# A change to a kernel

A Trainium2 kernel in raw Bass. Each change is traced through the code before it is run; then its result is given, and at the end why.

## The inputs

From the reference program:

~~~python
kernel_name = 'mk_lm_tower_d1_tok_ids1024_r4_5d1fcb'
~~~

The reference program's inputs, by name, type and shape:

~~~text
x: int32 [16, 128]
L0_tok_embedding: float32 [8000, 256]
L0_attn_ln_w: float32 [256]
L0_attn_ln_b: float32 [256]
L0_attn_W_in: float32 [1024, 256]
L0_attn_conv_w: float32 [512, 4]
L0_attn_conv_b: float32 [512]
L0_attn_W_xproj: float32 [48, 512]
L0_attn_W_dt: float32 [512, 16]
L0_attn_b_dt: float32 [512]
L0_attn_A_log: float32 [512, 16]
L0_attn_Dskip: float32 [512]
L0_attn_W_out: float32 [256, 512]
L0_ffn_router_w: float32 [8, 256]
L0_ffn_w1: float32 [8, 1024, 256]
L0_ffn_b1: float32 [8, 1024]
L0_ffn_w2: float32 [8, 256, 1024]
L0_ffn_b2: float32 [8, 256]
~~~

## The kernel

This version passes the check below. Parts that the changes do not touch are left out, as marked.

~~~python
from contextlib import ExitStack
import concourse.bass as bass
from concourse import mybir
ALU = mybir.AluOpType
ACT = mybir.ActivationFunctionType
F32 = mybir.dt.float32
F32R = mybir.dt.float32r
I32 = mybir.dt.int32
U32 = mybir.dt.uint32
AX_X = mybir.AxisListType.X
class Chain:
    def __init__(self, eng, sem):
        self.eng, self.sem, self.base, self.local = eng, sem, 0, 0
    def then(self, ins):
        ins.then_inc(self.sem, 1)
        self.local += 1
    def settle(self):
        self.eng.wait_ge(self.sem, self.base + self.local)
    def enter(self, turn, per_turn):
        self.start, self.per_turn = self.base + self.local, per_turn
        self.base, self.local = self.start + turn * per_turn, 0
    def leave(self, turns):
        assert self.local == self.per_turn, (self.local, self.per_turn)
        self.base, self.local = self.start + turns * self.per_turn, 0
def tower_kernel(nc, ids, emb_w, ln_w, ln_b, w_in, conv_w, conv_b, w_xp, w_dt, b_dt, a_log, d_skip,
                 w_out, w_router, w1, b1, w2, b2, out):
    P = 128
    VOCAB, C = emb_w.shape
    L, SEQS = ids.shape
    NTOK = SEQS * L
    DI = w_out.shape[0]
    NS = a_log.shape[1]
    R = w_dt.shape[0]
    PR = w_xp.shape[1]
    TAPS = conv_w.shape[1]
    E, _, H = w1.shape
    KC, ND, KH = C // P, DI // P, H // P
    GT = 4
    NG = SEQS // GT
    GW = GT * L
    TOPK = 2
    TILES = (TOPK * NTOK + E * (P - 1)) // P
    BANK = 512
    HB = H // BANK
    EPS = 1e-5
    A_LOG_MAX = 84.0
    CSL = 4
    ASL = 2
    NR = 2
    NT = ND - NR
    LOADS = 13
    HALF = 64
    HIGH = -(1 << 12)
    assert L == P and PR == R + 2 * NS and TILES % 2 == 1 and ND == CSL == GT and GW == BANK
    c_dram = nc.dram_tensor("c_rows", [NG * NS, GW], F32).ap()
    x2_dram = nc.dram_tensor("expert_in", [NTOK, C], F32).ap()
    sum_dram = nc.dram_tensor("sums", [NTOK + P, C], F32).ap()
    ctx = ExitStack()
    with ctx:
        def sb(name, shape, dt=F32):
            return ctx.enter_context(nc.sbuf_tensor(name, shape, dt))
        def sem(name):
            return ctx.enter_context(nc.semaphore(name))
        ident = sb("ident", [P, P])
        before = sb("before", [P, P])
        ones = sb("ones", [P, P])
        iota_p = sb("iota_p", [P, P])
# ... lines 68 to 97 left out
        router_sb = sb("router_sb", [P, KC, E])
        xt = sb("xt", [P, 2, C])
        xT = sb("xT", [P, KC * P])
        hact = sb("hact", [P, H])
        hT = sb("hT", [P, KH * P])
        yt = sb("yt", [P, 2, C])
        proj_hl = sb("proj_hl", [P, NG, GW], F32R)
        pick_b = sb("pick_b", [P, NS], F32R)
        warm = sb("warm", [P, 1])
        zero_row = sb("zero_row", [P, C])
        WORDS = 160 * 256
        arena = sb("arena", [P, WORDS])
        at = [0]
        def carve(*shape):
            size = 1
            for n in shape:
                size *= n
            v = arena[:, at[0]:at[0] + size]
            at[0] += size
            assert at[0] <= WORDS, at
            if len(shape) == 2:
                v = v.rearrange("p (a b) -> p a b", b=shape[1])
            elif len(shape) == 3:
                v = v.rearrange("p (a b c) -> p a b c", b=shape[1], c=shape[2])
            return v
        xconv = carve(NG, ND, GW)
        zgate = carve(NG, ND, GW)
        dt_sb = carve(NG, ND, GW)
        wxp_sb = carve(ND, P)
        wdt_sb = carve(DI)
# ... lines 128 to 131 left out
        convb_sb = carve(ND)
        bdt_sb = carve(ND)
        a_sb = carve(ND, NS)
        dskip_sb = carve(ND)
        bT = carve(GT, NG * NS)
        dtu = carve(ND, GW)
        x1tmp = carve(2, C)
        x2 = carve(GT, C)
        x1 = x2
        front_at = at[0]
        win_sb = carve(KC, 2 * DI)
        xnT = carve(KC, GW)
        conv_acc = carve(ND, GW)
        sp_e = carve(ND, GW)
        sp_t = dtu
        sp_r = carve(ND, GW)
        at[0] = front_at
        h_buf = carve(ND, GW)
        dbu = carve(NR, GW)
        decay = carve(ASL, GW)
        g_buf = carve(ND, GW)
        c_bc = carve(CSL, GW)
        yg = carve(ND, GW)
        x2T = hact[:, :]
        proj_hi = yt[:, :, :].rearrange("p k c -> p (k c)")
        dtuT = hT[:, :].rearrange("p (j c) -> p j c", j=GT)
        wT = [v[:, :, :] for v in (xt, yt)]
        assert NT * P == C and GT == 4
        projT = xt[:, :, :].rearrange("p k c -> p (k c)")
        xn4 = hact[:, :].rearrange("p (j c) -> p j c", c=C)
        xnT = hT[:, :].rearrange("p (c t) -> p c t", t=GW)
        assert GT * KC * P == H
        at[0] = 0
        w1_sb = carve(E, KC, H)
        w2_sb = carve(E, KH, C)
        assert KC * H == KH * C == ND * GW and E == 2 * NG
        b1_bc = carve(E, H)
        b2_bc = h_res[:, 0:E, :]
        W2_EARLY = 2
        at[0] = E * KC * H + W2_EARLY * KH * C
        hot_b = carve(TOPK * SEQS, P)
        to_add = carve(TOPK * SEQS, 3, TILES)
        top8 = carve(SEQS, 8)
        idx8 = carve(SEQS, 8).bitcast(U32)
        ex = carve(SEQS, E)
        ssum = carve(SEQS)
# ... lines 178 to 202 left out
        psum = [ctx.enter_context(nc.psum_tensor(f"bank{b}", [P, BANK], F32)) for b in range(8)]
        y_ps, dbt_ps, b_ps, o_ps = psum[0:ND], psum[4:4 + NT], psum[6], psum[7]
        rank_ps, count_ps, order_ps = psum[3], psum[4], psum[5]
        up_ps, turn_ps, xturn_ps, down_ps = psum[0:2], psum[2:4], psum[6], psum[7]
        names = """ids_in weights_in setup_done ids_clean rows_clear a_bounded a_exp a_neg
            var1_ready rstd1_ready var2_ready rstd2_ready xn_ready xnT_ready in_ready step_ready
            conv_started conv_done xconv_ready zgate_ready proj_ready c_stored step_read step_logged dt_ready dt2_ready split_ready c_kept b_turned bT_ready
            dtu_turned dtuT_ready wT_ready wT_used dbt_ready
            pool_turns dve_turns act_turns dtu_ready decay_ready b_ready dbu_ready scan_ready g_ready g_used y_ready y_read yg_ready mix_ready
            h2_ready var3_ready rstd3_ready x2_ready x2_stored h2_stored x2_turned x2T_ready logits_ready
            logits_read mixer_done shifted expo_ready hot_ready ranks_ready order_ready onehots_ready lists_ready warmed
# ... lines 214 to 221 left out
        def bc(ap, axis, *shape):
            return ap.unsqueeze(axis).broadcast_to([P, *shape])
        def seqs(ap):
            return ap.rearrange("p (s t) -> p s t", t=L)
        MIX0, MIX1, TURN0, TURN1, TURN2 = 2, 4, 8, 10, 12
        xz_ps, turned_ps, proj_ps = psum[0:ND], psum[ND:ND + KC], psum[6]
        step_ps = [psum[7], psum[4], psum[5], psum[6]]
        bturn_ps = psum[6]
        X_AT, Z_AT, IN, STEP = KC, KC + ND, KC + 2 * ND, 1 + ND
        block = ctx.enter_context(nc.Block())
        @block.sync
        def _(sp):
# ... lines 234 to 253 left out
            with sp.Fori(0, NG) as g:
                sp.wait_ge(s["proj_ready"], g + 1)
                sp.dma_start(c_dram[bass.ts(g, NS), :], projT[R + NS:PR, :]).then_inc(s["c_stored"], 16)
                sp.wait_ge(s["c_stored"], g * 16 + 16)
                sp.sem_inc(s["c_kept"], 1)
# ... lines 259 to 261 left out
            def load_c(q, k):
                sp.dma_start(c_bc[:, k, :], c_dram[bass.ds(q, 1), :].broadcast_to([P, GW])).then_inc(c_in[k], 16)
            for k in range(CSL):
                load_c(k, k)
            def next_c(m, k):
                q = m * CSL + k
                sp.wait_ge(s["g_ready"], ND + ND * (q - CSL + 1))
                load_c(q, k)
            def load_w1(e):
                sp.dma_start(w1_sb[:, e, :, :], w1[e].rearrange("(k p) h -> p k h", p=P)).then_inc(e_in[e], 16)
            def load_w2(e):
                sp.dma_start(w2_sb[:, e, :, :], w2[e].rearrange("(k p) c -> p k c", p=P)).then_inc(e_in[e], 16)
            MG = NS // CSL
# ... lines 275 to 310 left out
        def _(pool):
# ... lines 312 to 330 left out
            def gather(g):
                for i in range(g * GT, g * GT + GT):
                    nc.gpsimd.indirect_dma_start(
                        out=h_res[:, i, :], out_offset=None, in_=emb_w,
                        in_offset=bass.IndirectOffsetOnAxis(ap=id_u[:, i:i + 1], axis=0)).then_inc(emb_in[min(g, 2)], 16)
            def inputs(g):
                pool.wait_ge(s["var1_ready"], g + 1)
                nc.gpsimd.tensor_tensor(rstdf[:, :], varf[:, :], power[:, 0:GT], ALU.pow).then_inc(s["rstd1_ready"], 1)
                pool.wait_ge(s["var2_ready"], g + 1)
                nc.gpsimd.tensor_tensor(rstdg[:, :], varg[:, :], power[:, 0:GT], ALU.pow).then_inc(s["rstd2_ready"], 1)
            def past():
                pool.sem_inc(s["pool_turns"], 1)
            def steps(g):
                for d in range(ND // 2):
                    k = d
                    pool.wait_ge(s["step_logged"], g * ND + d + 1)
                    past()
                    chain.then(nc.gpsimd.tensor_scalar(sp_t[:, k, :], sp_e[:, d, :], 1.0, -1.0, ALU.add, ALU.add))
                    chain.settle()
                    past()
                    chain.then(nc.gpsimd.tensor_tensor(sp_t[:, k, :], sp_e[:, d, :], sp_t[:, k, :], ALU.subtract))
                    chain.settle()
                    past()
                    chain.then(nc.gpsimd.tensor_tensor(sp_t[:, k, :], sp_t[:, k, :], dt_sb[:, g, d, :], ALU.add))
                    chain.settle()
                    past()
                    nc.gpsimd.tensor_tensor(dt_sb[:, g, d, :], sp_t[:, k, :], sp_r[:, d, :],
                                            ALU.add).then_inc(s["dt_ready"], 1)
# ... lines 359 to 370 left out
            steps(NG - 1)
            pool.sem_inc(s["g_ready"], ND)
            def products(m):
                for k in range(CSL):
                    for d in range(ND):
                        u = (m * CSL + k) * ND + d
                        if d == 0:
                            pool.wait_ge(c_in[k], 16 * m + 16)
                        pool.wait_ge(s["scan_ready"], ASL + u + 1)
                        pool.wait_ge(s["g_used"], u + 1)
                        nc.gpsimd.tensor_tensor(g_buf[:, d, :], h_buf[:, d, :], c_bc[:, k, :],
                                                ALU.mult).then_inc(s["g_ready"], 1)
            def root(g):
                pool.wait_ge(s["var3_ready"], g + 1)
                nc.gpsimd.tensor_tensor(rstdh[:, :], varh[:, :], power[:, 0:GT], ALU.pow).then_inc(s["rstd3_ready"], 1)
            MG = NS // CSL
# ... lines 387 to 395 left out
            def load_x(i, k, turned=True):
                pool.wait_ge(s["from_ready"], i + 1)
                if turned:
                    pool.wait_ge(s["xt_turned"], i - 1)
                past()
                nc.gpsimd.indirect_dma_start(
                    out=xt[:, k, :], out_offset=None, in_=x2_dram,
                    in_offset=bass.IndirectOffsetOnAxis(ap=from_u[k][:, :], axis=0)).then_inc(x_in[k], 16)
            def add_y(i, k, first=False):
                pool.wait_ge(s["to_ready"], i + 1)
                pool.wait_ge(s["yt_ready"], i + 2)
                if not first:
                    pool.wait_ge(s["yt_added"], 16 * i)
                    pool.sem_inc(s["yt_free"], 1)
                past()
                nc.gpsimd.indirect_dma_start(
                    out=sum_dram, out_offset=bass.IndirectOffsetOnAxis(ap=to_u[k][:, :], axis=0),
                    in_=yt[:, k, :], in_offset=None, compute_op=ALU.add).then_inc(s["yt_added"], 16)
            pool.wait_ge(s["x2_stored"], 16 * NG)
            load_x(0, 0, False)
# ... lines 416 to 419 left out
            load_x(3, 1)
            add_y(0, 0, True)
            with pool.Fori(0, (TILES - 5) // 2) as m:
                for k in range(2):
                    load_x(2 * m + k + 4, k)
                    add_y(2 * m + k + 1, 1 - k)
            for i in range(TILES - 4, TILES):
                if i + 3 < TILES:
                    load_x(i + 3, (i + 3) % 2)
                add_y(i, i % 2)
        @block.scalar
        def _(act):
            chain = Chain(act, s["act_chain"])
            for ahead in ("logits_read", "xconv_ready", "step_read", "hT0_ready", "xT_ready"):
                act.sem_inc(s[ahead], 1)
            act.wait_ge(s["a_bounded"], 1)
            nc.scalar.activation(a_sb, a_sb, ACT.Exp).then_inc(s["a_exp"], 1)
            act.wait_ge(s["weights_in"], 16 * LOADS)
            def store_post(g):
                act.wait_ge(s["h2_ready"], g * GT + GT)
                act.dma_start(sum_dram[bass.ts(g, GW), :].rearrange("(j p) c -> p j c", p=P),
                              h_res[:, bass.ts(g, GT), :]).then_inc(s["h2_stored"], 16)
                act.wait_ge(s["x2_ready"], g * GT + GT)
                act.dma_start(x2_dram[bass.ts(g, GW), :].rearrange("(j p) c -> p j c", p=P),
                              x2).then_inc(s["x2_stored"], 16)
            def turned(g):
                for c in range(KC):
                    act.wait_ge(s["in_ready"], g * IN + c + 1)
                    nc.scalar.activation(xnT[:, c, :], turned_ps[c][:, :], ACT.Identity,
                                         bias=lnb_sb[:, c:c + 1], scale=lnw_sb[:, c:c + 1]).then_inc(s["xnT_ready"], 1)
            def conv_starts(g):
                for d in range(ND):
                    if not (isinstance(g, int) and g == 0):
                        act.wait_ge(s["xconv_ready"], 1 + (g - 1) * ND + d + 1)
                    act.wait_ge(s["in_ready"], g * IN + X_AT + d + 1)
                    nc.scalar.activation(conv_acc[:, d, :], xz_ps[d][:, :], ACT.Identity,
                                         bias=convb_sb[:, d:d + 1],
                                         scale=convw_sb[:, d, TAPS - 1:TAPS]).then_inc(s["conv_started"], 1)
            def conv_outs(g):
                for d in range(ND):
                    act.wait_ge(s["conv_done"], g * ND + d + 1)
                    nc.scalar.activation(xconv[:, g, d, :], conv_acc[:, d, :],
                                         ACT.Silu).then_inc(s["xconv_ready"], 1)
            def gates(g):
                for d in range(ND):
                    act.wait_ge(s["in_ready"], g * IN + Z_AT + d + 1)
                    nc.scalar.activation(zgate[:, g, d, :], xz_ps[d][:, :],
                                         ACT.Silu).then_inc(s["zgate_ready"], 1)
            def projected(g):
                act.wait_ge(s["step_ready"], g * STEP + 1)
                act.wait_ge(s["split_ready"], 1 + 2 * g)
                act.wait_ge(s["c_kept"], 1 + g)
                nc.scalar.activation(projT, proj_ps[:, :], ACT.Copy).then_inc(s["proj_ready"], 1)
            def step_inputs(g):
                act.wait_ge(s["dt_ready"], 1 + g * (ND // 2))
                act.wait_ge(s["dt2_ready"], 1 + g * (ND // 2))
                for d in range(ND):
                    act.wait_ge(s["step_ready"], g * STEP + d + 2)
                    chain.then(nc.scalar.activation(sp_e[:, d, :], step_ps[d][:, :], ACT.Abs,
                                                    bias=bdt_sb[:, d:d + 1]))
                    nc.scalar.activation(sp_r[:, d, :], step_ps[d][:, :], ACT.Relu,
                                         bias=bdt_sb[:, d:d + 1]).then_inc(s["step_read"], 1)
            def steps(g):
                chain.settle()
                chain.then(nc.scalar.activation(sp_e, sp_e, ACT.Exp, scale=-1.0))
                chain.settle()
                for d in range(ND):
                    nc.scalar.activation(dt_sb[:, g, d, :], sp_e[:, d, :], ACT.Ln,
                                         bias=1.0).then_inc(s["step_logged"], 1)
            turned(0)
            conv_starts(0)
            conv_outs(0)
            gates(0)
            with act.Fori(1, NG) as g:
                chain.enter(g - 1, ND + 1)
                turned(g)
                projected(g - 1)
                conv_starts(g)
                step_inputs(g - 1)
                conv_outs(g)
                steps(g - 1)
                gates(g)
                chain.leave(NG - 1)
            projected(NG - 1)
            step_inputs(NG - 1)
            steps(NG - 1)
            act.wait_ge(s["a_neg"], 1)
            nc.scalar.activation(warm[:, :], a_sb[:, 0, 0:1], ACT.Exp).then_inc(s["warmed"], 1)
            act.wait_ge(s["dt_ready"], 1 + NG * ND // 2)
            act.wait_ge(s["dt2_ready"], 1 + NG * ND // 2)
            act.wait_ge(s["bT_ready"], NG)
            act.wait_ge(s["c_kept"], 1 + NG)
            act.wait_ge(s["split_ready"], 1 + 2 * NG)
            def past():
                act.sem_inc(s["act_turns"], 1)
            def inputs_turned(g):
                for b in range(NT):
                    act.wait_ge(s["dtu_turned"], g * NT + b + 1)
                    nc.scalar.activation(dtuT[:, :, bass.ts(b, P)],
                                         dbt_ps[b][:, :].rearrange("p (j c) -> p j c", j=GT),
                                         ACT.Copy).then_inc(s["dtuT_ready"], 1)
            def with_b(q, half):
                if half == 0:
                    act.wait_ge(s["wT_used"], 1 + q)
                for j in range(2):
                    nc.scalar.activation(wT[half][:, j, :], dtuT[:, 2 * half + j, :], ACT.Copy,
                                         scale=bT[:, 2 * half + j, bass.ds(q, 1)]).then_inc(s["wT_ready"], 1)
            def decay_of(g, n, d):
                act.wait_ge(s["scan_ready"], (g * NS + n) * ND + d + 1)
                if isinstance(n, int):
                    past()
                nc.scalar.activation(seqs(decay[:, d % ASL, :])[:, :, 1:L], seqs(dt_sb[:, g, d, :])[:, :, 1:L],
                                     ACT.Exp, scale=a_sb[:, d, bass.ds(n, 1)]).then_inc(s["decay_ready"], 1)
            def first_decays(g):
                decay_of(g, 0, 0)
                decay_of(g, 0, 1)
                inputs_turned(g)
                act.wait_ge(s["dtuT_ready"], g * NT + NT)
                with_b(g * NS, 0)
                with_b(g * NS, 1)
                decay_of(g, 0, 2)
                decay_of(g, 0, 3)
            def decays(g, n0, n1):
                with act.Fori(n0, n1) as n:
                    for d in range(ND):
                        if d < 2:
                            with_b(g * NS + n, d)
                        decay_of(g, n, d)
            def x2T_copy(g, half):
                act.wait_ge(s["x2_turned"], 2 * g + half + 1)
                nc.scalar.activation(x2T[:, bass.ts(half, BANK)], o_ps[:, :], ACT.Copy).then_inc(s["x2T_ready"], 1)
            def logits_copy(g):
                act.wait_ge(s["logits_ready"], g + 1)
                past()
                nc.scalar.activation(lg[:, bass.ts(g, GT), :], o_ps[:, 0:GT * E].rearrange("p (i e) -> p i e", e=E),
                                     ACT.Copy).then_inc(s["logits_read"], 1)
            first_decays(0)
            decays(0, 1, NS)
# ... lines 558 to 573 left out
            def xT_copy(i):
                act.wait_ge(s["xt_turned"], i + 1)
                nc.scalar.activation(xT[:, :], xturn_ps[:, 0:KC * P], ACT.Copy).then_inc(s["xT_ready"], 1)
            def gelu(i):
                for b in range(HB):
                    act.wait_ge(s["biased"], HB * i + b + 1)
                    nc.scalar.activation(hact[:, bass.ts(b, BANK)], up_ps[b][:, :],
                                         ACT.Gelu_apprx_tanh).then_inc(s["hact_ready"], 1)
            def hT_copy(i):
                act.wait_ge(s["hid_turned"], 2 * i + 1)
                nc.scalar.activation(hT[:, 0:BANK], turn_ps[0][:, :], ACT.Copy).then_inc(s["hT0_ready"], 1)
            xT_copy(0)
            gelu(0)
# ... lines 587 to 595 left out
        def _(dve):
            chain = Chain(dve, s["dve_chain"])
            for ahead in ("dbu_ready", "yg_ready", "hT1_ready", "yt_ready", "dt2_ready",
                          "split_ready"):
                dve.sem_inc(s[ahead], 1)
            dve.wait_ge(s["ids_in"], 16)
            chain.then(nc.vector.tensor_copy(id_f[:, :], id_raw[:, :]))
# ... lines 603 to 612 left out
            dve.wait_ge(s["weights_in"], 16 * LOADS)
            nc.vector.tensor_scalar(a_sb, a_sb, A_LOG_MAX, None, ALU.min).then_inc(s["a_bounded"], 1)
            chain.settle()
            dve.wait_ge(s["a_exp"], 1)
            nc.vector.tensor_scalar(a_sb, a_sb, -1.0, None, ALU.mult).then_inc(s["a_neg"], 1)
            def first_norm(dst, i):
                return nc.vector.tensor_scalar(dst, h_res[:, bass.ds(i, 1), :], mean1[:, bass.ds(i, 1)],
                                               rstd1[:, bass.ds(i, 1)], ALU.subtract, ALU.mult)
            def past():
                dve.sem_inc(s["dve_turns"], 1)
            def variances(g, mv, var, ready):
                past()
                for j in range(GT):
                    chain.then(nc.vector.bn_aggr(mv[:, j, :], st[:, j, :]))
                chain.settle()
                nc.vector.tensor_scalar(var[:, :], mv[:, :, 1], EPS, None, ALU.add).then_inc(s[ready], 1)
            def first_norms(g):
                if not (isinstance(g, int) and g == 0):
                    dve.wait_ge(s["xn_ready"], g * GT)
                for j in range(GT):
                    i = g * GT + j
                    chain.then(nc.vector.tensor_scalar(h_res[:, bass.ds(i, 1), :], h_res[:, bass.ds(i, 1), :],
                                                       id_ok[:, bass.ds(i, 1)], None, ALU.mult))
                chain.settle()
                past()
                for j in range(GT):
                    chain.then(nc.vector.bn_stats(st[:, j, :], h_res[:, bass.ds(g * GT + j, 1), :]))
# ... lines 640 to 642 left out
                for j in range(GT):
                    chain.then(nc.vector.tensor_scalar(x1[:, j, :], h_res[:, bass.ds(g * GT + j, 1), :], mvf[:, j, 0:1],
                                                       rstdf[:, j:j + 1], ALU.subtract, ALU.mult))
                chain.then(nc.vector.tensor_scalar(mean1[:, bass.ts(g, GT)], mvf[:, :, 0], 1.0, None, ALU.mult))
                chain.then(nc.vector.tensor_scalar(rstd1[:, bass.ts(g, GT)], rstdf[:, :], 1.0, None, ALU.mult))
                chain.settle()
                past()
                for j in range(GT):
                    chain.then(nc.vector.bn_stats(st[:, j, :], x1[:, j, :]))
                chain.settle()
                variances(g, mvg, varg, "var2_ready")
            def second_norms(g):
                if not (isinstance(g, int) and g == 0):
                    dve.wait_ge(s["in_ready"], (g - 1) * IN + KC)
                dve.wait_ge(s["rstd2_ready"], g + 1)
                for j in range(GT):
                    nc.vector.tensor_scalar(xn4[:, j, :], x1[:, j, :], mvg[:, j, 0:1], rstdg[:, j:j + 1],
                                            ALU.subtract, ALU.mult).then_inc(s["xn_ready"], 1)
            def convs(g):
                for back in range(1, TAPS):
                    for d in range(ND):
# ... lines 664 to 670 left out
                        if back < TAPS - 1:
                            chain.then(ins)
                        else:
                            ins.then_inc(s["conv_done"], 1)
                    if back < TAPS - 1:
                        chain.settle()
            def split(g):
                dve.wait_ge(s["proj_ready"], g + 1)
                dve.wait_ge(s["split_ready"], 1 + 2 * g)
                past()
                chain.then(nc.vector.tensor_scalar(proj_hi.bitcast(I32), projT.bitcast(I32), HIGH, None,
                                                   ALU.bitwise_and))
                chain.settle()
                past()
                nc.vector.tensor_scalar(proj_hl[0:HALF, g, :], proj_hi[0:HALF, :], 1.0, None,
                                        ALU.mult).then_inc(s["split_ready"], 1)
                nc.vector.tensor_tensor(proj_hl[HALF:P, g, :], projT[HALF:P, :], proj_hi[HALF:P, :],
                                        ALU.subtract).then_inc(s["split_ready"], 1)
                dve.wait_ge(s["b_turned"], g + 1)
                past()
                nc.vector.tensor_scalar(bT[:, :, bass.ts(g, NS)],
                                        bturn_ps[:, :].rearrange("p (j r) -> p j r", r=P)[:, :, R:R + NS],
                                        1.0, None, ALU.mult).then_inc(s["bT_ready"], 1)
            def steps(g):
                for d in range(ND // 2, ND):
                    dve.wait_ge(s["step_logged"], g * ND + d + 1)
                    chain.then(nc.vector.tensor_scalar(sp_t[:, d, :], sp_e[:, d, :], 1.0, -1.0, ALU.add, ALU.add))
                chain.settle()
                for d in range(ND // 2, ND):
                    chain.then(nc.vector.tensor_tensor(sp_t[:, d, :], sp_e[:, d, :], sp_t[:, d, :], ALU.subtract))
                chain.settle()
                for d in range(ND // 2, ND):
                    chain.then(nc.vector.tensor_tensor(sp_t[:, d, :], sp_t[:, d, :], dt_sb[:, g, d, :], ALU.add))
                chain.settle()
                for d in range(ND // 2, ND):
                    nc.vector.tensor_tensor(dt_sb[:, g, d, :], sp_t[:, d, :], sp_r[:, d, :],
                                            ALU.add).then_inc(s["dt2_ready"], 1)
            dve.wait_ge(emb_in[0], 16 * GT)
            first_norms(0)
            second_norms(0)
            dve.wait_ge(emb_in[1], 16 * GT)
# ... lines 712 to 726 left out
            split(NG - 1)
            steps(NG - 1)
            dve.wait_ge(s["dt_ready"], 1 + NG * ND // 2)
            dve.wait_ge(s["dt2_ready"], 1 + NG * ND // 2)
            for k in range(ASL):
                nc.vector.memset(seqs(decay[:, k, :])[:, :, 0:1], 0.0).then_inc(s["scan_ready"], 1)
            def inputs(g, turned):
                if turned and not (isinstance(g, int) and g == 0):
                    dve.wait_ge(s["dtu_turned"], g * NT)
                for d in range(NR, ND) if turned else range(NR):
                    nc.vector.tensor_tensor(dtu[:, d, :], dt_sb[:, g, d, :], xconv[:, g, d, :],
                                            ALU.mult).then_inc(s["dtu_ready"], 1)
            def step(g, n, between=None):
                q = g * NS + n
                def input_of(d):
                    if d == 0:
                        dve.wait_ge(s["dtu_ready"], g * ND + ND)
                        dve.wait_ge(s["b_ready"], q + 1)
                    nc.vector.tensor_tensor(dbu[:, d, :], dtu[:, d, :], b_ps[:, :], ALU.mult
                                            ).then_inc(s["dbu_ready"], 1)
                def scan_of(d):
                    u = q * ND + d
                    dve.wait_ge(s["decay_ready"], u + 1)
                    if d < NR:
                        dve.wait_ge(s["dbu_ready"], 1 + q * NR + d + 1)
                    else:
                        dve.wait_ge(s["dbt_ready"], q * NT + d - NR + 1)
                    dve.wait_ge(s["g_ready"], u + 1)
                    source = dbu[:, d, :] if d < NR else dbt_ps[d - NR][:, :]
                    nc.vector.tensor_tensor_scan(h_buf[:, d, :], decay[:, d % ASL, :], source, 0.0,
                                                 ALU.mult, ALU.add).then_inc(s["scan_ready"], 1)
                for d in range(NR):
                    input_of(d)
                for d in range(ND):
                    if d == NR and between:
                        between()
                    scan_of(d)
            def with_skip(g):
                for d in range(ND):
                    dve.wait_ge(s["y_ready"], g * ND + d + 1)
                    nc.vector.scalar_tensor_tensor(
                        out=yg[:, d, :], in0=xconv[:, g, d, :], scalar=dskip_sb[:, d:d + 1], in1=y_ps[d][:, :],
                        op0=ALU.mult, op1=ALU.add).then_inc(s["y_read"], 1)
            def gated(g, half):
                for d in (2 * half, 2 * half + 1):
                    dve.wait_ge(s["y_read"], g * ND + d + 1)
                    nc.vector.tensor_tensor(yg[:, d, :], yg[:, d, :], zgate[:, g, d, :],
                                            ALU.mult).then_inc(s["yg_ready"], 1)
            def residual(g, half):
                for j in (2 * half, 2 * half + 1):
                    chain.then(first_norm(x1tmp[:, j % 2, :], g * GT + j))
                chain.settle()
                for j in (2 * half, 2 * half + 1):
                    i = g * GT + j
                    chain.then(nc.vector.tensor_tensor(h_res[:, bass.ds(i, 1), :], h_res[:, bass.ds(i, 1), :],
                                                       x1tmp[:, j % 2:j % 2 + 1, :], ALU.add))
            def mixed(g, half):
                chain.settle()
                dve.wait_ge(s["mix_ready"], 2 * g + half + 1)
                for j in (2 * half, 2 * half + 1):
                    i = g * GT + j
                    nc.vector.tensor_tensor(h_res[:, bass.ds(i, 1), :], h_res[:, bass.ds(i, 1), :],
                                            o_ps[:, bass.ts(j % 2, C)].unsqueeze(1), ALU.add
                                            ).then_inc(s["h2_ready"], 1)
                dve.wait_ge(s["h2_ready"], g * GT + 2 * half + 2)
                past()
                for j in (2 * half, 2 * half + 1):
                    chain.then(nc.vector.bn_stats(st[:, j, :], h_res[:, bass.ds(g * GT + j, 1), :]))
                chain.settle()
            def third_norm(g):
                if not (isinstance(g, int) and g == 0):
                    dve.wait_ge(s["x2_stored"], g * 16)
                    dve.wait_ge(s["x2_turned"], g * 2)
                dve.wait_ge(s["rstd3_ready"], g + 1)
                for j in range(GT):
                    nc.vector.tensor_scalar(x2[:, j, :], h_res[:, bass.ds(g * GT + j, 1), :], mvh[:, j, 0:1],
                                            rstdh[:, j:j + 1], ALU.subtract, ALU.mult).then_inc(s["x2_ready"], 1)
# ... lines 804 to 835 left out
            with_skip(NG - 1)
            for half in range(2):
                gated(NG - 1, half)
            for half in range(2):
                residual(NG - 1, half)
                mixed(NG - 1, half)
            dve.sem_inc(s["mixer_done"], 1)
            variances(NG - 1, mvh, varh, "var3_ready")
            third_norm(NG - 1)
# ... lines 845 to 951 left out
            def from_index(i, k):
                nc.vector.tensor_scalar(from_u[k][:, :], from_t[:, bass.ds(i, 1)], 1.0, None,
                                        ALU.mult).then_inc(s["from_ready"], 1)
            def bias_up(i):
                e = dve.value_load(tile_e[0:1, bass.ds(i, 1)], min_val=0, max_val=E - 1)
                for b in range(HB):
                    dve.wait_ge(s["up_ready"], HB * i + b + 1)
                    nc.vector.tensor_tensor(up_ps[b][:, :], up_ps[b][:, :],
                                            b1_bc[:, bass.ds(e, 1), bass.ts(b, BANK)], ALU.add
                                            ).then_inc(s["biased"], 1)
            def hT_copy(i):
                dve.wait_ge(s["hid_turned"], 2 * i + 2)
                nc.vector.tensor_copy(hT[:, BANK:2 * BANK], turn_ps[1][:, :]).then_inc(s["hT1_ready"], 1)
            def weigh(i, k, chained):
                e = dve.value_load(tile_e[0:1, bass.ds(i, 1)], min_val=0, max_val=E - 1)
                dve.wait_ge(s["yt_free"], i + 1)
                nc.vector.tensor_scalar(to_u[k][:, :], to_t[:, bass.ds(i, 1)], 1.0, None,
                                        ALU.mult).then_inc(s["to_ready"], 1)
                dve.wait_ge(s["down_ready"], i + 1)
                chained.then(nc.vector.tensor_tensor(yt[:, k, :], down_ps[:, 0:C], b2_bc[:, bass.ds(e, 1), :], ALU.add))
                chained.settle()
                nc.vector.tensor_scalar(yt[:, k, :], yt[:, k, :], gate_t[:, bass.ds(i, 1)], None,
                                        ALU.mult).then_inc(s["yt_ready"], 1)
# ... lines 975 to 990 left out
            for i in range(TILES - 3, TILES):
# ... lines 992 to 994 left out
                weigh(i, i % 2, chain)
        @block.tensor
        def _(pe):
            def mm(dst, lhsT, rhs, first=True, last=True):
                return nc.tensor.matmul(dst, lhsT, rhs, start=first, stop=last)
            pe.wait_ge(s["setup_done"], 3)
            pe.wait_ge(s["rows_clear"], 3)
            pe.wait_ge(s["weights_in"], 16 * LOADS)
            def turn_rows(g):
                if not (isinstance(g, int) and g == 0):
                    pe.wait_ge(s["step_read"], 1 + (g - 1) * ND)
                pe.wait_ge(s["xn_ready"], g * GT + GT)
                for c in range(KC):
                    for j in range(GT):
                        ins = nc.tensor.transpose(turned_ps[c][:, bass.ts(j, P)], xn4[:, j, bass.ts(c, P)], ident[:, :])
                    ins.then_inc(s["in_ready"], 1)
            def inputs(g, gate):
                for d in range(ND):
                    if gate:
                        pe.wait_ge(s["conv_done"], g * ND + d + 1)
                    elif not (isinstance(g, int) and g == 0):
                        pe.wait_ge(s["zgate_ready"], (g - 1) * ND + d + 1)
                    if d == 0 and not gate:
                        pe.wait_ge(s["xnT_ready"], g * KC + KC)
                    for c in range(KC):
                        ins = mm(xz_ps[d][:, :], win_sb[:, c, bass.ts(ND * gate + d, P)], xnT[:, c, :],
                                 c == 0, c == KC - 1)
                    ins.then_inc(s["in_ready"], 1)
            def project(g):
                pe.wait_ge(s["xconv_ready"], 1 + g * ND + ND)
                pe.wait_ge(s["step_read"], 1 + g * ND)
                for d in range(ND):
                    ins = mm(proj_ps[:, :], wxp_sb[:, d, :], xconv[:, g, d, :], d == 0, d == ND - 1)
                ins.then_inc(s["step_ready"], 1)
            def steps(g):
                pe.wait_ge(s["proj_ready"], g + 1)
                for j in range(GT):
                    ins = nc.tensor.transpose(bturn_ps[:, bass.ts(j, P)], projT[:, bass.ts(j, P)], ident[:, :])
                ins.then_inc(s["b_turned"], 1)
                for d in range(ND):
                    if d == ND - 1:
                        pe.wait_ge(s["bT_ready"], g + 1)
                    mm(step_ps[d][:, :], wdt_sb[0:R, bass.ts(d, P)], projT[0:R, :]
                       ).then_inc(s["step_ready"], 1)
            turn_rows(0)
# ... lines 1040 to 1048 left out
            steps(NG - 1)
            pe.sem_inc(s["wT_used"], 1)
            pe.sem_inc(s["g_used"], ND)
            pe.wait_ge(s["dt_ready"], 1 + NG * ND // 2)
            pe.wait_ge(s["dt2_ready"], 1 + NG * ND // 2)
            pe.wait_ge(s["split_ready"], 1 + 2 * NG)
            def b_row(g, n):
                pe.wait_ge(s["dbu_ready"], 1 + (g * NS + n) * NR)
                mm(b_ps[:, :], pick_b[:, n:n + 1].broadcast_to([P, P]),
                   proj_hl[:, g, :]).then_inc(s["b_ready"], 1)
            def turn_inputs(g):
                pe.wait_ge(s["dtu_ready"], g * ND + NT)
                pe.wait_ge(s["scan_ready"], ASL + g * NS * ND)
                for b in range(NT):
                    for j in range(GT):
                        ins = nc.tensor.transpose(dbt_ps[b][:, bass.ts(j, P)], dtu[:, NR + b, bass.ts(j, P)],
                                                  ident[:, :])
                    ins.then_inc(s["dtu_turned"], 1)
            def turn_back(q, b):
                pe.wait_ge(s["wT_ready"], GT * q + GT)
                pe.wait_ge(s["scan_ready"], ASL + (q - 1) * ND + NR + b + 1)
                for j in range(GT):
                    ins = nc.tensor.transpose(dbt_ps[b][:, bass.ts(j, P)], wT[j // 2][:, j % 2, bass.ts(b, P)],
                                              ident[:, :])
                ins.then_inc(s["dbt_ready"], 1)
                if b == NT - 1:
                    pe.wait_ge(s["dbt_ready"], q * NT + NT)
                    pe.sem_inc(s["wT_used"], 1)
            def y_add(g, n, turned=True):
                for d in range(ND):
                    if turned and d >= NR:
                        turn_back(g * NS + n + 1, d - NR)
                    if n == 0 and not (isinstance(g, int) and g == 0):
                        pe.wait_ge(s["y_read"], (g - 1) * ND + d + 1)
                    pe.wait_ge(s["g_ready"], ND + (g * NS + n) * ND + d + 1)
                    mm(y_ps[d][:, :], ident[:, :], g_buf[:, d, :], n == 0, n == NS - 1).then_inc(s["g_used"], 1)
            def y_tell(g):
                for d in range(ND):
                    pe.wait_ge(s["g_used"], ND + (g * NS + NS - 1) * ND + d + 1)
                    pe.sem_inc(s["y_ready"], 1)
            def mix(g, half):
                if half == 0:
                    pe.wait_ge(s["yg_ready"], 1 + g * ND + ND)
                    pe.wait_ge(s["logits_read"], 1 + g)
                else:
                    pe.wait_ge(s["h2_ready"], g * GT + 2)
                for j in (2 * half, 2 * half + 1):
                    for d in range(ND):
                        ins = mm(o_ps[:, bass.ts(j % 2, C)], yg[:, d, bass.ts(j, P)], wout_sb[:, d, :],
                                 d == 0, d == ND - 1)
                ins.then_inc(s["mix_ready"], 1)
            def turn(g, half):
                if half == 0:
                    pe.wait_ge(s["x2_ready"], g * GT + GT)
                else:
                    pe.wait_ge(s["x2T_ready"], 2 * g + 1)
                for j in (2 * half, 2 * half + 1):
                    for c in range(KC):
                        ins = nc.tensor.transpose(o_ps[:, bass.ts((j % 2) * KC + c, P)], x2[:, j, bass.ts(c, P)],
                                                  ident[:, :])
                ins.then_inc(s["x2_turned"], 1)
            def logits(g):
                pe.wait_ge(s["x2T_ready"], 2 * g + 2)
                for j in range(GT):
                    for c in range(KC):
                        ins = mm(o_ps[:, bass.ts(j, E)], x2T[:, bass.ts(j * KC + c, P)], router_sb[:, c, :],
                                 c == 0, c == KC - 1)
                ins.then_inc(s["logits_ready"], 1)
            def scan_group(g, post, last=False):
                turn_inputs(g)
                for b in range(NT):
                    turn_back(g * NS, b)
                for n in range(NS):
# ... lines 1122 to 1125 left out
                    y_add(g, n, n + 1 < NS)
                    if post and n == MIX0:
                        mix(g - 1, 0)
                    if post and n == MIX1:
                        mix(g - 1, 1)
                    if post and n == TURN0:
                        turn(g - 1, 0)
                    if post and n == TURN1:
                        turn(g - 1, 1)
                    if post and n == TURN2:
                        logits(g - 1)
                y_tell(g)
# ... lines 1138 to 1156 left out
            def turn_x(i, k, m):
                pe.wait_ge(x_in[k], 16 * m + 16)
                pe.wait_ge(s["xT_ready"], 1 + i)
                for c in range(KC):
                    ins = nc.tensor.transpose(xturn_ps[:, bass.ts(c, P)], xt[:, k, bass.ts(c, P)], ident[:, :])
                ins.then_inc(s["xt_turned"], 1)
            def up(i):
                e = pe.value_load(tile_e[0:1, bass.ds(i, 1)], min_val=0, max_val=E - 1)
                pe.wait_ge(s["experts_ready"], e + 1)
                pe.wait_ge(s["xT_ready"], 1 + i + 1)
                for b in range(HB):
                    for c in range(KC):
                        ins = mm(up_ps[b][:, :], xT[:, bass.ts(c, P)],
                                 w1_sb[:, bass.ds(e, 1), c, bass.ts(b, BANK)], c == 0, c == KC - 1)
                    ins.then_inc(s["up_ready"], 1)
            def turn_h(i):
                for b in range(2):
                    pe.wait_ge(s["hact_ready"], HB * i + b + 1)
                    pe.wait_ge(s[("hT0_ready", "hT1_ready")[b]], 1 + i)
                    for j in range(4):
                        ins = nc.tensor.transpose(turn_ps[b][:, bass.ts(j, P)], hact[:, bass.ts(4 * b + j, P)],
                                                  ident[:, :])
                    ins.then_inc(s["hid_turned"], 1)
            def down(i):
                e = pe.value_load(tile_e[0:1, bass.ds(i, 1)], min_val=0, max_val=E - 1)
                pe.wait_ge(s["yt_ready"], 1 + i)
                pe.wait_ge(s["hT0_ready"], 1 + i + 1)
                pe.wait_ge(s["hT1_ready"], 1 + i + 1)
                for h in range(KH):
                    ins = mm(down_ps[:, 0:C], hT[:, bass.ts(h, P)], w2_sb[:, bass.ds(e, 1), h, :],
                             h == 0, h == KH - 1)
                ins.then_inc(s["down_ready"], 1)
# ... lines 1189 to 1205 left out
def kernel(x, L0_tok_embedding, L0_attn_ln_w, L0_attn_ln_b, L0_attn_W_in, L0_attn_conv_w, L0_attn_conv_b,
# ... lines 1207 to 1221 left out
    for name, a in given.items():
        a = _np.ascontiguousarray(a)
        arrays[f"in_{name}"] = a
        args.append(nc.dram_tensor(f"in_{name}", a.shape, _mybir.dt.from_np(a.dtype), kind="ExternalInput").ap())
    seqs, length = x.shape
    shape = (seqs, length, L0_tok_embedding.shape[1])
    args.append(nc.dram_tensor("out", shape, _mybir.dt.float32, kind="ExternalOutput").ap())
# ... lines 1229 to 1232 left out
~~~

## The check

Each version is built for the chip and then run in the instruction-level simulator with its race detector on. The run must end, and the outputs must be finite and agree with the reference within bounds. A version can fail by a data race, a semaphore race, a deadlock, NaN or inf, wrong values, a read of memory that it has not written, or a refusal by the build. The simulator fills memory that was never written with NaN and refuses most reads of bytes that still belong to an earlier tile.

## Change 1, to the kernel above

~~~diff
--- before.py
+++ after.py
@@ -46,7 +46,7 @@
     A_LOG_MAX = 84.0
     CSL = 4
     ASL = 2
-    NR = 2
+    NR = 3
     NT = ND - NR
     LOADS = 13
     HALF = 64
@@ -147,16 +147,17 @@
         sp_r = carve(ND, GW)
         at[0] = front_at
         h_buf = carve(ND, GW)
-        dbu = carve(NR, GW)
+        dbu2 = carve(2, GW)
         decay = carve(ASL, GW)
         g_buf = carve(ND, GW)
         c_bc = carve(CSL, GW)
         yg = carve(ND, GW)
         x2T = hact[:, :]
         proj_hi = yt[:, :, :].rearrange("p k c -> p (k c)")
-        dtuT = hT[:, :].rearrange("p (j c) -> p j c", j=GT)
-        wT = [v[:, :, :] for v in (xt, yt)]
-        assert NT * P == C and GT == 4
+        dtuT = hT[:, 0:GT * NT * P].rearrange("p (j c) -> p j c", j=GT)
+        wT = xt[:, :, :].rearrange("p k c -> p (k c)").rearrange("p (j c) -> p j c", j=GT)
+        dbu = [dbu2[:, 0, :], dbu2[:, 1, :], yt[:, :, :].rearrange("p k c -> p (k c)")]
+        assert GT * NT * P == 2 * C == GW and len(dbu) == NR and GT == 4
         projT = xt[:, :, :].rearrange("p k c -> p (k c)")
         xn4 = hact[:, :].rearrange("p (j c) -> p j c", c=C)
         xnT = hT[:, :].rearrange("p (c t) -> p c t", t=GW)
@@ -435,6 +436,8 @@
             act.wait_ge(s["a_bounded"], 1)
             nc.scalar.activation(a_sb, a_sb, ACT.Exp).then_inc(s["a_exp"], 1)
             act.wait_ge(s["weights_in"], 16 * LOADS)
+            def past():
+                act.sem_inc(s["act_turns"], 1)
             def store_post(g):
                 act.wait_ge(s["h2_ready"], g * GT + GT)
                 act.dma_start(sum_dram[bass.ts(g, GW), :].rearrange("(j p) c -> p j c", p=P),
@@ -473,6 +476,11 @@
             def step_inputs(g):
                 act.wait_ge(s["dt_ready"], 1 + g * (ND // 2))
                 act.wait_ge(s["dt2_ready"], 1 + g * (ND // 2))
+                act.wait_ge(s["b_turned"], g + 1)
+                past()
+                nc.scalar.activation(bT[:, :, bass.ts(g, NS)],
+                                     bturn_ps[:, :].rearrange("p (j r) -> p j r", r=P)[:, :, R:R + NS],
+                                     ACT.Copy).then_inc(s["bT_ready"], 1)
                 for d in range(ND):
                     act.wait_ge(s["step_ready"], g * STEP + d + 2)
                     chain.then(nc.scalar.activation(sp_e[:, d, :], step_ps[d][:, :], ACT.Abs,
@@ -510,8 +518,6 @@
             act.wait_ge(s["bT_ready"], NG)
             act.wait_ge(s["c_kept"], 1 + NG)
             act.wait_ge(s["split_ready"], 1 + 2 * NG)
-            def past():
-                act.sem_inc(s["act_turns"], 1)
             def inputs_turned(g):
                 for b in range(NT):
                     act.wait_ge(s["dtu_turned"], g * NT + b + 1)
@@ -522,7 +528,7 @@
                 if half == 0:
                     act.wait_ge(s["wT_used"], 1 + q)
                 for j in range(2):
-                    nc.scalar.activation(wT[half][:, j, :], dtuT[:, 2 * half + j, :], ACT.Copy,
+                    nc.scalar.activation(wT[:, 2 * half + j, :], dtuT[:, 2 * half + j, :], ACT.Copy,
                                          scale=bT[:, 2 * half + j, bass.ds(q, 1)]).then_inc(s["wT_ready"], 1)
             def decay_of(g, n, d):
                 act.wait_ge(s["scan_ready"], (g * NS + n) * ND + d + 1)
@@ -686,11 +692,6 @@
                                         ALU.mult).then_inc(s["split_ready"], 1)
                 nc.vector.tensor_tensor(proj_hl[HALF:P, g, :], projT[HALF:P, :], proj_hi[HALF:P, :],
                                         ALU.subtract).then_inc(s["split_ready"], 1)
-                dve.wait_ge(s["b_turned"], g + 1)
-                past()
-                nc.vector.tensor_scalar(bT[:, :, bass.ts(g, NS)],
-                                        bturn_ps[:, :].rearrange("p (j r) -> p j r", r=P)[:, :, R:R + NS],
-                                        1.0, None, ALU.mult).then_inc(s["bT_ready"], 1)
             def steps(g):
                 for d in range(ND // 2, ND):
                     dve.wait_ge(s["step_logged"], g * ND + d + 1)
@@ -742,7 +743,7 @@
                     if d == 0:
                         dve.wait_ge(s["dtu_ready"], g * ND + ND)
                         dve.wait_ge(s["b_ready"], q + 1)
-                    nc.vector.tensor_tensor(dbu[:, d, :], dtu[:, d, :], b_ps[:, :], ALU.mult
+                    nc.vector.tensor_tensor(dbu[d], dtu[:, d, :], b_ps[:, :], ALU.mult
                                             ).then_inc(s["dbu_ready"], 1)
                 def scan_of(d):
                     u = q * ND + d
@@ -752,15 +753,17 @@
                     else:
                         dve.wait_ge(s["dbt_ready"], q * NT + d - NR + 1)
                     dve.wait_ge(s["g_ready"], u + 1)
-                    source = dbu[:, d, :] if d < NR else dbt_ps[d - NR][:, :]
+                    source = dbu[d] if d < NR else dbt_ps[d - NR][:, :]
                     nc.vector.tensor_tensor_scan(h_buf[:, d, :], decay[:, d % ASL, :], source, 0.0,
                                                  ALU.mult, ALU.add).then_inc(s["scan_ready"], 1)
-                for d in range(NR):
-                    input_of(d)
+                input_of(0)
+                input_of(1)
                 for d in range(ND):
-                    if d == NR and between:
+                    if d == 2 and between:
                         between()
                     scan_of(d)
+                    if d + 2 < NR:
+                        input_of(d + 2)
             def with_skip(g):
                 for d in range(ND):
                     dve.wait_ge(s["y_ready"], g * ND + d + 1)
@@ -1068,7 +1071,7 @@
                 pe.wait_ge(s["wT_ready"], GT * q + GT)
                 pe.wait_ge(s["scan_ready"], ASL + (q - 1) * ND + NR + b + 1)
                 for j in range(GT):
-                    ins = nc.tensor.transpose(dbt_ps[b][:, bass.ts(j, P)], wT[j // 2][:, j % 2, bass.ts(b, P)],
+                    ins = nc.tensor.transpose(dbt_ps[b][:, bass.ts(j, P)], wT[:, j, bass.ts(b, P)],
                                               ident[:, :])
                 ins.then_inc(s["dbt_ready"], 1)
                 if b == NT - 1:
~~~

### Trace

1. Hunks in order.
   - `NR` goes 2→3, so `NT` goes 2→1.
   - The arena carve `dbu` becomes `dbu2`, still two slabs.
   - `dtuT` shrinks to the first `GT*NT*P` columns of `hT`, `wT` becomes one view of `xt`, and `dbu[2]` is a view of `yt`.
   - ACT's `past` (act_turns) moves earlier.
   - ACT `step_inputs` gains a wait on b_turned, the copy `bturn_ps`→`bT`, and the bT_ready increment. DVE `split` loses all three.
   - `with_b` and `turn_back` index `wT` anew.
   - DVE `step` issues input 0, input 1, scan 0, input 2, scan 1, scan 2, scan 3, with `between` at d == 2.

2. Shapes. KC=C/128, `NT * P == C` held with NT=2, so C=256, and GW=512. The new assert gives 4·1·128 = 2·256 = 512, and `len(dbu)` is 3. H = GT·KC·P = 1024, so `hT` has 1024 columns and the 512-column slice fits. `dtuT` and `wT` are [P,4,128]. `dbt_ps` is psum[4:5], and `dbt_ps[0]` split by j=4 gives [P,4,128], equal to `dtuT[:, :, bass.ts(0, P)]`. `dbu2` takes the same 1024 words as before, so no later carve moves.

3. Values of the turned path. `turn_inputs` transposes `dtu[:, NR + b]` = dtu[3]. ACT scales each token row by `bT[:, j, q]`, and `turn_back` transposes back to channel by token. `scan_of(3)` reads `dbt_ps[0]`. Slab 2 now comes from `dtu[2] * b_ps`, the formula of slabs 0 and 1. Every slab has one source.

4. Does `dbu[2]` on `yt` meet another user? `proj_hi` is written and read by DVE in `split`. The first `input_of` waits b_ready, and PE issues `b_row` only after `split_ready >= 1 + 2 * NG`, so both readers of `proj_hi` have completed. The old user `wT[1]` is gone from `yt`. `weigh` writes `yt` later, behind `chain.settle()` waits that prove the last scans complete, and `scan_of(2)` waits for its producer through dbu_ready. The bytes are written in each step before scan 2 reads them.

5. Does `wT` on `xt` overwrite `projT` too early? ACT waits c_kept 1+NG for the stores of C and split_ready 1+2NG for DVE. PE's reads of `projT` finish before the last step_ready count that ACT waits in `step_inputs(NG - 1)`, as matmuls complete in program order. Later, `load_x` follows from_ready, which comes after the final scans on DVE; scan 3 of the last q waited for the dbt_ready of its transpose. That closes the far end.

6. Counts of dbu_ready, initially 1, with three per step. Step q=0: input 0 makes 2, input 1 makes 3; scan 0 waits 1+0+0+1=2, then input 2 makes 4; scan 1 waits 3, scan 2 waits 4. Middle q=7: base 1+21=22, so the scans wait 23, 24, 25, all issued beforehand. Last q of the run has the same form. `b_row` for q waits 1+3q, meaning all three reads of `b_ps` for q-1 are complete. The overwrite of bank 6 is ordered.

7. Can delaying input 2 behind scan 0 make a cycle? Suppose PE waits for input 2 of step q before `y_add(q)`. Scan 0 of q needs decay (q,0), which needs scan_ready 4q+1: with ASL=2 that is scan 2 of q-1. It also needs product (q-1,0), which needs g_used of (q-2,0), already issued by PE. ACT's `with_b(q, 0)` in front of that decay needs wT_used 1+q, given by `turn_back(q-1)`, issued in `y_add(q-2)`. None needs the blocked PE instruction. The exact place of `b_row` is in left-out lines of `scan_group`.

8. `turn_back` with NT=1. In `y_add`, only d=3 calls `turn_back(q+1, 0)`. It waits wT_ready 4(q+1)+4 and scan_ready 2+4q+3+0+1 = 4q+6, exactly scan 3 of q, the last reader of `dbt_ps[0]`. dbt_ready becomes q+2, which scan 3 of q+1 awaits as (q+1)+1. `b == NT - 1` holds at b=0, so wT_used rises once per q. For q=0 the scan wait is 2-4+4=2, met by the memsets of `decay`.

9. One `wT` buffer: does `with_b(q, 1)` need its own wait? Half 0 waits wT_used 1+q, after all four transposes of q-1 have completed, and half 1 follows on ACT. PE reads only after all four increments of q. Safe.

10. dtu_ready. `inputs(g, True)` covers d=3 with one increment and `inputs(g, False)` d=0..2 with three; `turn_inputs` waits 4g+1 and step waits 4g+4. For group 1, DVE waits dtu_turned ≥ 1 before rewriting slab 3. `between` at d == 2 runs after input 2 is issued. Its call sites lie in left-out lines.

11. ACT's new copy. ACT may read PSUM; `bT` is fp32 in SBUF and the function is Copy. Bank 6: PE transposes finish, b_turned g+1 is waited, ACT reads, bT_ready g+1 is raised, and PE waits that before writing `step_ps[3]`, the same bank. No collision. `bT` is later read by ACT after `bT_ready >= NG`. The copy is outside the chain, so the ACT chain count stays ND+1 per turn. `past` is now defined before its first use, and its semaphore is only incremented here.

12. Does the move to ACT close a cycle? ACT runs `projected(g - 1)`, `conv_starts(g)`, then `step_inputs(g - 1)`. PE `steps(g-1)` stops at d=3 for bT_ready. A cycle arises only if PE issues `inputs(g, False)` after `steps(g-1)`, since `conv_starts(g)` needs those matmuls. That order sits in lines 1040 to 1048, left out, and cannot be settled from print. The ACT order, conv starts before step inputs, is consistent with PE doing the x inputs first. The dt_ready and dt2_ready waits in front of the copy concern the previous group, whose work is not behind this bT_ready.

13. Waits removed with DVE's block: only b_turned. `projected(g)` protects `projT` from PE's earlier reads by step_ready g*STEP+1, which follows the old transposes on PE. Bank 6 before `b_row` is protected by PE's own bT_ready wait and by the final dt_ready and dt2_ready waits, which follow ACT's reads of `step_ps[3]`. Nothing else leaned on DVE's wait.

14. Weighing. No printed line gives a fault. The riskiest new access is ACT's read of bank 6 in `step_inputs`, closed by `pe.wait_ge(s["bT_ready"], g + 1)` before the fourth step matmul. The remaining doubt is a deadlock through the unseen PE order of step 12. A pass is expected.

Verdict before the run: it passes the check (chance of passing: 84 in 100).

### Result

The version passed the check.

## Why change 1 passed

A near version failed with a data race:

~~~text
RaceCondition: Single-core race (core 0)
WRITE(yt) without proper synchronization with prior op READ(yt) which is DVE instruction #241, but this WRITE is only synchronized with DVE instructions through #240.
Prior Instruction I-2403 : DVE TensorScalarPtr wait:S[g_ready]>=R[DVE_tmp_2396] out=[dt.float32@arena_set+31584:[[40960, 128], [1, 512]]] in=[dt.float32@arena_set+33632:[[40960, 128], [1, 512]], 0, dt.float32@yt_set:[[512, 128], [1, 512]]] op0=AluOpType.mult reverse0=False op1=AluOpType.add reverse1=False apply_transpose=False is_tensor_scalar_addr=False is_scalar_tensor_tensor=True is_tensor_tensor_scan=True negate_second_output=False  update:S[scan_ready]++1
[cut]
~~~

From that version to this one:

~~~diff
--- before.py
+++ after.py
@@ -757,10 +757,12 @@
                     nc.vector.tensor_tensor_scan(h_buf[:, d, :], decay[:, d % ASL, :], source, 0.0,
                                                  ALU.mult, ALU.add).then_inc(s["scan_ready"], 1)
-                for d in range(NR):
-                    input_of(d)
+                input_of(0)
+                input_of(1)
                 for d in range(ND):
                     if d == 2 and between:
                         between()
                     scan_of(d)
+                    if d + 2 < NR:
+                        input_of(d + 2)
             def with_skip(g):
                 for d in range(ND):
~~~

The easiest break is `dbu[2]`, which lies on `yt`: `input_of(2)` of step q overwrites what scan 2 of step q-1 reads. The message requires synchronization even between two DVE instructions, so queue order does not count.

Here `scan_of(0)` comes first. It waits `decay_ready` 4q+1. Before that decay, ACT waits `scan_ready` `(g * NS + n) * ND + d + 1` = 4q+1. Two of those counts are the `decay` memsets, so 4q-1 scans are complete, the last being scan 2 of q-1. The `input_of(d + 2)` after `scan_of(d)` therefore writes `yt` behind that read.

The near version issued every input before scan 0. The last decay wait DVE had then passed was that of scan 3 of q-1: ACT had waited 4q, so 4q-2 scans, through scan 1 only. The message fits: the prior read of `yt` is a `tensor_tensor_scan` (I-2403), DVE #241, and the write is ordered only through #240. The write is not named; likely it is `input_of(2)` of the following step. Slabs 0 and 1 are already covered by that 4q-2, which is why they may stay in front.

On a chip. No chip run of this version is shown, and a pass in the simulator leaves that open.

The trace in hindsight. The forecast was right, but the deciding reuse was never tested. Step 4 checked `yt` against `proj_hi` and `weigh`, not against scan 2 of the previous step. Step 7 computed the needed fact, "with ASL=2 that is scan 2 of q-1", only to rule out a cycle. The last step named bank 6 as riskiest. Steps 7, 10 and 12 leaned on left-out lines; the run settles step 12's doubt about a deadlock through the PE order, in the simulator.

To carry over. When a buffer rewritten each step on the same engine is added, count which earlier read the semaphore waits passed so far prove complete, and compare it with the buffer's last reader; moving a write across one wait can decide it.
